# A change to a kernel

A Trainium2 kernel in raw Bass for eight cores. Each change is traced through the code before it is run; then its result is given, and at the end why.

## The inputs

From the reference program:

~~~python
kernel_name = 'mk_seq_postln_d1_jaxref_1024_a2efdd'
def setup_inputs(seed: int = 0):
    np.random.seed(seed)
    _w = jnp.asarray
    def _L0_attn_setup():
        import jax, jax.numpy as jnp
        import numpy as np
        B, T, D, H = (64, 512, 1024, 1024)
        key = jax.random.key(seed)
        k1, k2, k3 = jax.random.split(key, 3)
        scale = 0.02
        return {'x': jax.random.normal(k1, (B, T, D), dtype=jnp.float32), 'Wi': jax.random.normal(k2, (H, D), dtype=jnp.float32) * scale, 'bi': jnp.zeros((H,), dtype=jnp.float32), 'Wh': jax.random.normal(k3, (H, H), dtype=jnp.float32) * scale, 'bh': jnp.zeros((H,), dtype=jnp.float32)}
    _L0_attn_in = _L0_attn_setup()
    def _L0_ffn_setup():
        import jax, jax.numpy as jnp
        import numpy as np
        TOP_K = 4
        N_GROUP = 4
        TOPK_GROUP = 2
        ROUTED_SCALING = 1.0
        def _route(x_flat, gate_weight, e_bias):
            T = x_flat.shape[0]
            E = gate_weight.shape[0]
            logits = jnp.einsum('th,eh->te', x_flat, gate_weight)
            scores = jax.nn.sigmoid(logits)
            scores_for_choice = scores + e_bias[None, :]
            grp = scores_for_choice.reshape(T, N_GROUP, E // N_GROUP)
            top2, _ = jax.lax.top_k(grp, 2)
            group_scores = top2.sum(axis=-1)
            _, group_idx = jax.lax.top_k(group_scores, TOPK_GROUP)
            group_mask = jax.nn.one_hot(group_idx, N_GROUP, dtype=scores.dtype).sum(axis=1)
            score_mask = jnp.repeat(group_mask, E // N_GROUP, axis=1)
            tmp_scores = jnp.where(score_mask > 0, scores_for_choice, 0.0)
            _, topk_idx = jax.lax.top_k(tmp_scores, TOP_K)
            topk_weight = jnp.take_along_axis(scores, topk_idx, axis=1)
            denom = topk_weight.sum(axis=-1, keepdims=True) + 1e-20
            topk_weight = topk_weight / denom * ROUTED_SCALING
            return (topk_idx, topk_weight)
        key = jax.random.key(seed)
        k1, k2, k3, k4, k5 = jax.random.split(key, 5)
        B, S, H, I, E = (1, 2048, 1024, 512, 16)
        hidden_states = jax.random.normal(k1, (B, S, H), dtype=jnp.float32)
        gate_weight = jax.random.normal(k2, (E, H), dtype=jnp.float32) * (1.0 / np.sqrt(H))
        e_bias = jnp.zeros((E,), dtype=jnp.float32)
        gate_proj = jax.random.normal(k3, (E, I, H), dtype=jnp.float32) * 0.02
        up_proj = jax.random.normal(k4, (E, I, H), dtype=jnp.float32) * 0.02
        down_proj = jax.random.normal(k5, (E, H, I), dtype=jnp.float32) * 0.02
        return {'hidden_states': hidden_states, 'gate_weight': gate_weight, 'e_bias': e_bias, 'gate_proj': gate_proj, 'up_proj': up_proj, 'down_proj': down_proj}
    _L0_ffn_in = _L0_ffn_setup()
    _d = {
        "L0_attn_x": _L0_attn_in["x"],
        "L0_attn_Wi": _L0_attn_in["Wi"],
        "L0_attn_bi": _L0_attn_in["bi"],
        "L0_attn_Wh": _L0_attn_in["Wh"],
        "L0_attn_bh": _L0_attn_in["bh"],
        "L0_ffn_gate_weight": _L0_ffn_in["gate_weight"],
        "L0_ffn_e_bias": _L0_ffn_in["e_bias"],
        "L0_ffn_gate_proj": _L0_ffn_in["gate_proj"],
        "L0_ffn_up_proj": _L0_ffn_in["up_proj"],
        "L0_ffn_down_proj": _L0_ffn_in["down_proj"],
    }
    _x0 = _d["L0_attn_x"]
    _d["L0_attn_x"] = jax.random.normal(jax.random.fold_in(jax.random.key(seed), 1), (8, 2048, 1024), dtype=_x0.dtype)
    del _x0
    return _d
~~~

## The kernel

This version passes the check below.

~~~python
import numpy as np
from contextlib import ExitStack
import concourse.bass as bass
import concourse.mybir as mybir
from concourse.bass_utils import run_bass_kernel_spmd
F32 = mybir.dt.float32
F16 = mybir.dt.float16
AF = mybir.ActivationFunctionType
OP = mybir.AluOpType
AX = mybir.AxisListType
D = 1024
T = 2048
NE = 16
II = 512
KC = D // 128
BIG = 65536.0
NT = 256
NTILE = T // NT
NSUB = T // 128
HR = 512
NP = 24
NS = 3
PSZ = 8192
FEAT = np.arange(D).reshape(4, 8, 32).transpose(1, 0, 2).reshape(D)
class Lane:
    def __init__(self, gen):
        self.gen = gen
        self.due = next(gen, None)
    def go(self, now):
        if self.due is None or self.due > now:
            return False
        self.due = next(self.gen, None)
        return True
def build_nc():
    nc = bass.Bass("TRN2", target_bir_lowering=False)
    x_fm = nc.dram_tensor("x_fm", [D, T], F32, kind="ExternalInput")
    wiT = nc.dram_tensor("wiT", [D, D], F32, kind="ExternalInput")
    whT = nc.dram_tensor("whT", [D, D], F32, kind="ExternalInput")
    b_in = nc.dram_tensor("b_in", [2, D], F32, kind="ExternalInput")
    gwT = nc.dram_tensor("gwT", [D, NE], F32, kind="ExternalInput")
    ebias = nc.dram_tensor("ebias", [1, NE], F32, kind="ExternalInput")
    moe_w = nc.dram_tensor("moe_w", [NP, 128, PSZ], F32, kind="ExternalInput")
    ident = nc.dram_tensor("ident", [128, 128], F16, kind="ExternalInput")
    invD_in = nc.dram_tensor("invD_in", [128, 128], F16, kind="ExternalInput")
    cidx_in = nc.dram_tensor("cidx_in", [128, 36], F32, kind="ExternalInput")
    w16 = nc.dram_tensor("w16", [NP, 128, PSZ], F16, kind="Internal")
    outT = nc.dram_tensor("outT", [D, T], F32, kind="ExternalOutput")
    es = ExitStack()
    with es:
        def sb(name, shape, dt):
            return es.enter_context(nc.sbuf_tensor(name, shape, dt))
        def psum(name):
            return es.enter_context(nc.psum_tensor(name, [128, 512], F32))
        def sem(name):
            return es.enter_context(nc.semaphore(name))
        id_sb = sb("id_sb", [128, 128], F16)
        invD_sb = sb("invD_sb", [128, 128], F16)
        cidx = sb("cidx", [128, 36], F32)
        eb_bc = sb("eb_bc", [128, NE], F32)
        gwT16 = sb("gwT16", [128, KC * NE], F16)
        bi_bc = sb("bi_bc", [128, 256], F32)
        bh_bc = sb("bh_bc", [128, 256], F32)
        warm = sb("warm", [128, 1], F32)
        mhalf = sb("mhalf", [128, 1], F32)
        wiT16 = sb("wiT16", [128, KC * D], F16)
        whT16 = sb("whT16", [128, KC * D], F16)
        x16 = [sb(f"x16_{i}", [128, KC * NT], F16) for i in range(2)]
        xi = [sb(f"xi{i}", [128, 256], F16) for i in range(2)]
        hist = sb("hist", [128, KC * HR], F16)
        h0 = sb("h0", [128, KC], F16)
        zt = [sb(f"zt{i}", [128, 128], F32) for i in range(2)]
        ru = [sb(f"ru{i}", [128, KC * NT], F32) for i in range(3)]
        u16 = [sb(f"u16_{i}", [128, KC * NT], F16) for i in range(2)]
        r16s = sb("r16s", [128, KC * 128], F16)
        r2s = sb("r2s", [128, KC * 128], F16)
        st_sb = sb("st_sb", [128, 256], F32)
        m2_sb = sb("m2_sb", [128, 128], F32)
        rs_sb = sb("rs_sb", [128, 128], F32)
        r16b = sb("r16b", [128, KC * NT], F16)
        r2b = sb("r2b", [128, KC * NT], F16)
        st2_sb = sb("st2_sb", [128, 512], F32)
        m22_sb = sb("m22_sb", [128, 256], F32)
        rs2_sb = sb("rs2_sb", [128, 256], F32)
        th_sb = sb("th_sb", [128, NE], F32)
        sc_sb = sb("sc_sb", [128, NE], F32)
        R = [sb(f"rtR{i}", [128, 16], F32) for i in range(4)]
        G = [sb(f"rtG{i}", [128, 4], F32) for i in range(3)]
        H = [sb(f"rtH{i}", [128, 1], F32) for i in range(2)]
        comb16 = sb("comb16", [128, NE], F16)
        wbc = [sb(f"wbc{i}", [128, NE * NT], F16) for i in range(2)]
        s1 = [sb(f"s1_{i}", [128, NT], F32) for i in range(4)]
        s1w = [sb(f"s1w{i}", [128, NT], F32) for i in range(4)]
        act16 = sb("act16", [128, 64 * NT], F16)
        wsl = [sb(f"wsl{i}", [128, PSZ], F16) for i in range(NS)]
        zp = [psum(f"z{i}") for i in range(2)]
        xps = psum("xps")
        mps = psum("mps")
        pp = [psum(f"pp{i}") for i in range(4)]
        s_cst, s_wi, s_wh, s_gw, s_bias = sem("cst"), sem("wi"), sem("wh"), sem("gw"), sem("bias")
        s_x16 = [sem(f"x16l{i}") for i in range(2)]
        s_xl = [sem(f"xl{i}") for i in range(2)]
        s_cast = [sem(f"cast{i}") for i in range(NP)]
        s_wl = [sem(f"wl{i}") for i in range(NS)]
        s_h0, s_z, s_ta, s_tb, s_ha, s_hb = sem("h0r"), sem("z"), sem("ta"), sem("tb"), sem("ha"), sem("hb")
        s_xp, s_xi = sem("xp"), sem("xi")
        s_m, s_mev = sem("m"), sem("mev")
        s_pr, s_r2 = sem("pr"), sem("r2")
        s_vc, s_rs, s_sub, s_un, s_u16, s_cb = sem("vc"), sem("rs"), sem("sub"), sem("un"), sem("u16r"), sem("cb")
        s_gu, s_sl, s_sw, s_act, s_dn, s_y = sem("gu"), sem("sl"), sem("sw"), sem("act"), sem("dn"), sem("y")
        s_var, s_var2 = sem("var"), sem("var2")
        s_p2, s_rs2, s_sub2, s_o, s_out = sem("p2"), sem("rs2"), sem("sub2"), sem("o"), sem("out")
        def cols(t, cc, n, lo, w, width):
            return bass.AP(t, cc * width + lo, [[t.shape[1], 128], [width, n], [1, w]])
        def rep(t, n, lo, w):
            return bass.AP(t, lo, [[t.shape[1], 128], [0, n], [1, w]])
        def h_chunk(t, b):
            if t == 0:
                return bass.AP(h0, b, [[KC, 128], [0, 32]])
            return bass.AP(hist, b * HR + (t - 1) % HR, [[KC * HR, 128], [0, 32]])
        unit_at, dn_at, st_at, lg_at, wb_at, ln2_at = {}, {}, {}, {}, {}, {}
        m_of = {}
        span = {}
        with nc.Block() as blk:
            @blk.tensor
            def _(te):
                def xi_mm(n, kc):
                    j = n // 8
                    for g in range(4):
                        mi = te.matmul(out=xps[32 * g:32 * g + 32, 0:256],
                                       lhsT=x16[j % 2][:, kc * NT + 32 * (n % 8): kc * NT + 32 * (n % 8) + 32],
                                       rhs=wiT16[:, kc * D + 256 * g: kc * D + 256 * (g + 1)],
                                       start=(kc == 0), stop=(kc == KC - 1),
                                       tile_position=(0, 32 * g), skip_group_check=True)
                        if kc == 0 and g == 0 and n > 0:
                            mi._wait_ge(s_xi, n)
                    if kc == KC - 1:
                        mi.then_inc(s_xp, 1)
                def inject(t):
                    for g in range(4):
                        mi = te.matmul(out=zp[t % 2][32 * g:32 * g + 32, 0:256],
                                       lhsT=bass.AP(id_sb, 32 * g + t % 32, [[128, 128], [0, 32]]),
                                       rhs=xi[(t // 32) % 2][:, :],
                                       start=True, stop=False, tile_position=(0, 32 * g),
                                       skip_group_check=True)
                        if t % 32 == 0 and g == 0:
                            mi._wait_ge(s_xi, t // 32 + 1)
                now = 0
                def moe():
                    for k in range(NTILE):
                        for q in range(64):
                            e, ic = divmod(q, 4)
                            n = NP * k + e
                            for half in range(2):
                                for kc in range(KC):
                                    yield (NT * (k + 1) + L_TILE if q == 0 and half == 0 and kc == 0 else 0)
                                    if half == 0 and kc == 0:
                                        if q == 0:
                                            te.wait_ge(s_u16, 4 * (k + 1))
                                        if ic == 0:
                                            te.wait_ge(s_wl[n % NS], 16 * (n // NS + 1))
                                    mi = te.matmul(out=pp[q % 4][:, NT * half:NT * (half + 1)],
                                                   lhsT=wsl[n % NS][:, 4096 * half + II * kc + 128 * ic:
                                                                    4096 * half + II * kc + 128 * (ic + 1)],
                                                   rhs=u16[k % 2][:, NT * kc:NT * (kc + 1)],
                                                   start=(kc == 0), stop=(kc == KC - 1), skip_group_check=True)
                                    if half == 0 and kc == 0:
                                        if q >= 4:
                                            mi._wait_ge(s_act, 64 * k + q - 3)
                                        elif k > 0:
                                            mi._wait_ge(s_y, 8 * (k - 1) + 5 + q)
                            mi.then_inc(s_gu, 1)
                            unit_at[k, q] = now
                        for h in range(KC):
                            n = NP * k + 16 + h
                            for i in range(64):
                                yield 0
                                if i == 0:
                                    te.wait_ge(s_wl[n % NS], 16 * (n // NS + 1))
                                mi = te.matmul(out=pp[h % 4][:, 0:NT], lhsT=wsl[n % NS][:, 128 * i:128 * (i + 1)],
                                               rhs=act16[:, NT * i:NT * (i + 1)],
                                               start=(i == 0), stop=(i == 63), skip_group_check=True)
                                if h == 0 and i == 0:
                                    mi._wait_ge(s_act, 64 * k + 61)
                                elif h == 0 and i >= 61:
                                    mi._wait_ge(s_act, 64 * k + i + 1)
                                elif h >= 4 and i == 0:
                                    mi._wait_ge(s_y, 8 * k + h - 3)
                                elif h >= 1 and i == 0:
                                    mi._wait_ge(s_act, 64 * k + 61 + h)
                            mi.then_inc(s_dn, 1)
                            dn_at[k, h] = now
                def small():
                    m = 0
                    for k in range(NTILE):
                        for half in range(2):
                            j = 2 * k + half
                            s0 = 128 * (j + 1)
                            for kc in range(KC):
                                for src, lo in ((r16s, 0), (r2s, 128)):
                                    yield s0 + L_ST
                                    if kc == 0 and lo == 0:
                                        te.wait_ge(s_r2, j + 1)
                                    mi = te.matmul(out=mps[:, lo:lo + 128], lhsT=invD_sb[:, :],
                                                   rhs=src[:, 128 * kc:128 * (kc + 1)],
                                                   start=(kc == 0 and lo == 0), stop=(kc == KC - 1),
                                                   skip_group_check=True)
                                    if kc == 0 and lo == 0 and m > 0:
                                        mi._wait_ge(s_mev, m)
                            mi.then_inc(s_m, 1)
                            m_of["st", j] = m
                            m += 1
                            st_at[j] = now
                            for kc in range(KC):
                                yield s0 + L_LG
                                if kc == 0:
                                    te.wait_ge(s_u16, 2 * (j + 1))
                                mi = te.matmul(out=mps[:, 0:NE],
                                               lhsT=u16[k % 2][:, NT * kc + 128 * half: NT * kc + 128 * (half + 1)],
                                               rhs=gwT16[:, NE * kc:NE * (kc + 1)],
                                               start=(kc == 0), stop=(kc == KC - 1), skip_group_check=True)
                                if kc == 0:
                                    mi._wait_ge(s_mev, m)
                            mi.then_inc(s_m, 1)
                            m_of["lg", j] = m
                            m += 1
                            lg_at[j] = now
                            for w in range(4):
                                for i in range(4):
                                    yield s0 + L_WB + 2 * w
                                    if w == 0 and i == 0:
                                        te.wait_ge(s_cb, j + 1)
                                    mi = te.matmul(out=mps[:, 128 * i:128 * (i + 1)],
                                                   lhsT=bass.AP(comb16, 4 * w + i, [[NE, 128], [0, 128]]),
                                                   rhs=id_sb[:, :], start=True, stop=True, skip_group_check=True)
                                    if i == 0:
                                        mi._wait_ge(s_mev, m)
                                mi.then_inc(s_m, 1)
                                m_of["wb", j, w] = m
                                m += 1
                                wb_at[j, w] = now
                        if k > 0:
                            yield from ln2(k - 1, m, NT * (k + 1) + L_TILE + L_LN2)
                            m += 1
                    yield from ln2(NTILE - 1, m, 10 ** 6)
                def ln2(k, m, due):
                    for kc in range(KC):
                        for src, lo in ((r16b, 0), (r2b, NT)):
                            yield due
                            assert (k, KC - 1) in dn_at
                            if kc == 0 and lo == 0:
                                te.wait_ge(s_mev, m)
                            mi = te.matmul(out=mps[:, lo:lo + NT], lhsT=invD_sb[:, :],
                                           rhs=src[:, NT * kc:NT * (kc + 1)],
                                           start=(kc == 0 and lo == 0), stop=(kc == KC - 1), skip_group_check=True)
                            if lo == 0:
                                mi._wait_ge(s_p2, 8 * k + kc + 1)
                    mi.then_inc(s_m, 1)
                    m_of["st2", k] = m
                    ln2_at[k] = now
                te.wait_ge(s_cst, 16 * 12)
                te.wait_ge(s_wi, 16)
                for kc in range(KC):
                    if kc == 0:
                        te.wait_ge(s_x16[0], 16)
                    xi_mm(0, kc)
                te.wait_ge(s_wh, 16)
                te.wait_ge(s_gw, 16)
                te.wait_ge(s_h0, 1)
                inject(0)
                main, side = Lane(moe()), Lane(small())
                room = 0.0
                while now < T or main.due is not None or side.due is not None:
                    if now < T:
                        t = now
                        for b in range(KC):
                            for g in range(4):
                                mi = te.matmul(out=zp[t % 2][32 * g:32 * g + 32, 0:256],
                                               lhsT=h_chunk(t, b),
                                               rhs=whT16[:, b * D + 256 * g: b * D + 256 * (g + 1)],
                                               start=False, stop=(b == KC - 1), tile_position=(0, 32 * g),
                                               skip_group_check=True)
                                if t > 0 and b == 0 and g == 0:
                                    mi._wait_ge(s_ha, t)
                                if t > 0 and b == 4 and g == 0:
                                    mi._wait_ge(s_hb, t)
                        mi.then_inc(s_z, 1)
                        if t + 1 < T:
                            inject(t + 1)
                        n = t // 32 + 1
                        if n < T // 32 and 8 <= t % 32 < 16:
                            if n % 8 == 0 and t % 32 == 8:
                                te.wait_ge(s_x16[(n // 8) % 2], 16 * (n // 16 + 1))
                            xi_mm(n, t % 32 - 8)
                    room += FILL if now < T else FILL_END
                    while room > 0:
                        if side.go(now):
                            room -= 0.5
                        elif main.go(now):
                            room -= 1.0
                        else:
                            room = 0.0
                    if main.due is None and side.due == 10 ** 6:
                        while side.due is not None:
                            side.go(10 ** 6)
                    now += 1
                span["steps"] = now
            @blk.scalar
            def _(sc):
                def silu():
                    for k in range(NTILE):
                        for q in range(64):
                            yield unit_at[k, q] + 1
                            sc.activation(out=s1[q % 4][:, :], in_=pp[q % 4][:, 0:NT],
                                          func=AF.Silu)._wait_ge(s_gu, 64 * k + q + 1).then_inc(s_sl, 1)
                def evac():
                    for k in range(NTILE):
                        for half in range(2):
                            j = 2 * k + half
                            yield st_at[j] + 1
                            sc.activation(out=st_sb[:, :], in_=mps[:, 0:256], func=AF.Copy
                                          )._wait_ge(s_m, m_of["st", j] + 1).then_inc(s_mev, 1)
                            for p in range(2):
                                yield lg_at[j] - 4 + 2 * p
                                sc.activation(out=cols(u16[k % 2], 4 * p, 4, 128 * half, 128, NT),
                                              in_=cols(ru[k % 3], 4 * p, 4, 128 * half, 128, NT),
                                              func=AF.Copy)._wait_ge(s_un, 2 * j + p + 1).then_inc(s_u16, 1)
                            yield lg_at[j] + 1
                            sc.activation(out=th_sb[:, :], in_=mps[:, 0:NE], func=AF.Tanh, scale=0.5
                                          )._wait_ge(s_m, m_of["lg", j] + 1).then_inc(s_mev, 1)
                            for w in range(4):
                                yield wb_at[j, w] + 1
                                sc.activation(out=cols(wbc[k % 2], 4 * w, 4, 128 * half, 128, NT),
                                              in_=mps[:, :].rearrange("p (e t) -> p e t", e=4),
                                              func=AF.Copy)._wait_ge(s_m, m_of["wb", j, w] + 1).then_inc(s_mev, 1)
                        if k > 0:
                            yield from evac2(k - 1)
                    yield from evac2(NTILE - 1)
                def evac2(k):
                    yield ln2_at[k] + 1
                    sc.activation(out=st2_sb[:, :], in_=mps[:, :], func=AF.Copy
                                  )._wait_ge(s_m, m_of["st2", k] + 1).then_inc(s_mev, 1)
                sc.activation(out=warm[:, :], in_=warm[:, :], func=AF.Silu)._wait_ge(s_h0, 1)
                main, side = Lane(silu()), Lane(evac())
                now = 0
                while now < T or main.due is not None or side.due is not None:
                    if now < T:
                        t = now
                        sc.activation(out=bass.AP(hist, t % HR, [[KC * HR, 128], [HR, 4]]),
                                      in_=bass.AP(zt[0], 0, [[128, 128], [32, 4]]),
                                      func=AF.Tanh)._wait_ge(s_ta, t + 1).then_inc(s_ha, 1)
                        sc.activation(out=bass.AP(hist, 4 * HR + t % HR, [[KC * HR, 128], [HR, 4]]),
                                      in_=bass.AP(zt[1], 0, [[128, 128], [32, 4]]),
                                      func=AF.Tanh)._wait_ge(s_tb, t + 1).then_inc(s_hb, 1)
                        main.go(now) or side.go(now)
                    else:
                        main.go(now)
                        side.go(now)
                    now += 1
            @blk.vector
            def _(v):
                vc = 0
                def xi_out():
                    for n in range(1, T // 32):
                        yield 32 * (n - 1) + 17
                        v.tensor_tensor(out=xi[n % 2][:, :], in0=xps[:, 0:256], in1=bi_bc[:, :],
                                        op=OP.add)._wait_ge(s_xp, n + 1).then_inc(s_xi, 1)
                def moe():
                    for k in range(NTILE):
                        for q in range(64):
                            yield unit_at[k, q] + 2
                            v.tensor_tensor(out=act16[:, NT * q:NT * (q + 1)], in0=pp[q % 4][:, NT:2 * NT],
                                            in1=s1w[q % 4][:, :], op=OP.mult
                                            )._wait_ge(s_sw, 64 * k + q + 1).then_inc(s_act, 1)
                        for h in range(KC):
                            yield dn_at[k, h] + 1
                            v.tensor_tensor(out=ru[k % 3][:, NT * h:NT * (h + 1)], in0=pp[h % 4][:, 0:NT],
                                            in1=ru[k % 3][:, NT * h:NT * (h + 1)], op=OP.add
                                            )._wait_ge(s_dn, 8 * k + h + 1).then_inc(s_y, 1)
                def ln1():
                    for k in range(NTILE):
                        for half in range(2):
                            j = 2 * k + half
                            yield st_at[j] + 2
                            v.tensor_tensor(out=m2_sb[:, :], in0=st_sb[:, 0:128], in1=st_sb[:, 0:128], op=OP.mult
                                            )._wait_ge(s_mev, m_of["st", j] + 1).then_inc(s_vc, 1)
                            tick()
                            v.scalar_tensor_tensor(out=m2_sb[:, :], in0=st_sb[:, 128:256], scalar=1e-5, in1=m2_sb[:, :],
                                                   op0=OP.add, op1=OP.subtract
                                            )._wait_ge(s_vc, vc).then_inc(s_var, 1)
                            for p in range(2):
                                yield 0
                                a = cols(ru[k % 3], 4 * p, 4, 128 * half, 128, NT)
                                v.tensor_tensor(out=a, in0=a, in1=rep(st_sb, 4, 0, 128),
                                                op=OP.subtract).then_inc(s_sub, 1)
                            for p in range(2):
                                yield 0
                                a = cols(ru[k % 3], 4 * p, 4, 128 * half, 128, NT)
                                if p == 0:
                                    v.wait_ge(s_rs, j + 1)
                                v.tensor_tensor(out=a, in0=a, in1=rep(rs_sb, 4, 0, 128),
                                                op=OP.mult)._wait_ge(s_sub, 2 * j + p + 1).then_inc(s_un, 1)
                            yield lg_at[j] + 2
                            yield from route(j)
                def tick():
                    nonlocal vc
                    vc += 1
                def route(j):
                    def done(i):
                        i._wait_ge(s_vc, vc).then_inc(s_vc, 1)
                        tick()
                    cj, cg, ce = cidx[:, 0:16], cidx[:, 16:20], cidx[:, 20:36]
                    by4 = lambda t: bass.AP(t, 0, [[16, 128], [4, 4], [1, 4]])
                    spread = lambda t: bass.AP(t, 0, [[4, 128], [1, 4], [0, 4]])
                    tt, ts, stt, red = v.tensor_tensor, v.tensor_scalar, v.scalar_tensor_tensor, v.tensor_reduce
                    v.wait_ge(s_mev, m_of["lg", j] + 1)
                    done(ts(out=sc_sb[:, :], in0=th_sb[:, :], scalar1=0.5, scalar2=0.5, op0=OP.mult, op1=OP.add))
                    done(tt(out=R[0][:, :], in0=sc_sb[:, :], in1=eb_bc[:, :], op=OP.add))
                    done(red(out=G[0][:, :], in_=by4(R[0]), axis=AX.X, op=OP.max))
                    done(tt(out=by4(R[1]), in0=by4(R[0]), in1=spread(G[0]), op=OP.is_equal))
                    yield 0
                    done(tt(out=R[1][:, :], in0=R[1][:, :], in1=cj, op=OP.mult))
                    done(red(out=G[1][:, :], in_=by4(R[1]), axis=AX.X, op=OP.min))
                    done(tt(out=by4(R[1]), in0=cj.rearrange("p (g i) -> p g i", g=4), in1=spread(G[1]), op=OP.is_equal))
                    done(stt(out=R[1][:, :], in0=R[1][:, :], scalar=-BIG, in1=R[0][:, :], op0=OP.mult, op1=OP.add))
                    yield 0
                    done(red(out=G[1][:, :], in_=by4(R[1]), axis=AX.X, op=OP.max))
                    done(tt(out=G[0][:, :], in0=G[0][:, :], in1=G[1][:, :], op=OP.add))
                    done(red(out=H[0][:, :], in_=G[0][:, :], axis=AX.X, op=OP.max))
                    done(stt(out=G[1][:, :], in0=G[0][:, :], scalar=H[0][:, 0:1], in1=cg, op0=OP.is_equal, op1=OP.mult))
                    yield 0
                    done(red(out=H[0][:, :], in_=G[1][:, :], axis=AX.X, op=OP.min))
                    done(ts(out=G[1][:, :], in0=cg, scalar1=H[0][:, 0:1], scalar2=None, op0=OP.is_equal))
                    done(stt(out=G[0][:, :], in0=G[1][:, :], scalar=-BIG, in1=G[0][:, :], op0=OP.mult, op1=OP.add))
                    done(red(out=H[0][:, :], in_=G[0][:, :], axis=AX.X, op=OP.max))
                    yield 0
                    done(stt(out=G[2][:, :], in0=G[0][:, :], scalar=H[0][:, 0:1], in1=cg, op0=OP.is_equal, op1=OP.mult))
                    done(red(out=H[0][:, :], in_=G[2][:, :], axis=AX.X, op=OP.min))
                    done(stt(out=G[1][:, :], in0=cg, scalar=H[0][:, 0:1], in1=G[1][:, :], op0=OP.is_equal, op1=OP.add))
                    done(tt(out=by4(R[0]), in0=by4(R[0]), in1=spread(G[1]), op=OP.mult))
                    yield 0
                    for pick in range(4):
                        src = R[0] if pick == 0 else R[1]
                        done(red(out=H[0][:, :], in_=src[:, :], axis=AX.X, op=OP.max))
                        done(stt(out=R[2][:, :], in0=src[:, :], scalar=H[0][:, 0:1], in1=ce,
                                 op0=OP.is_equal, op1=OP.mult))
                        done(red(out=H[0][:, :], in_=R[2][:, :], axis=AX.X, op=OP.min))
                        done(ts(out=R[2][:, :], in0=ce, scalar1=H[0][:, 0:1], scalar2=-BIG,
                                op0=OP.is_equal, op1=OP.mult))
                        done(tt(out=R[1][:, :], in0=src[:, :], in1=R[2][:, :], op=OP.add))
                        yield 0
                    done(tt(out=R[2][:, :], in0=R[1][:, :], in1=R[0][:, :], op=OP.is_lt))
                    done(tt(out=R[2][:, :], in0=R[2][:, :], in1=sc_sb[:, :], op=OP.mult))
                    done(red(out=H[0][:, :], in_=R[2][:, :], axis=AX.X, op=OP.add))
                    yield 0
                    done(ts(out=H[0][:, :], in0=H[0][:, :], scalar1=1e-20, scalar2=None, op0=OP.add))
                    done(v.reciprocal(out=H[1][:, :], in_=H[0][:, :]))
                    ts(out=comb16[:, :], in0=R[2][:, :], scalar1=H[1][:, 0:1], scalar2=None,
                       op0=OP.mult)._wait_ge(s_vc, vc).then_inc(s_cb, 1)
                def ln2():
                    for k in range(NTILE):
                        yield ln2_at[k] + 2
                        v.tensor_tensor(out=m22_sb[:, :], in0=st2_sb[:, 0:NT], in1=st2_sb[:, 0:NT], op=OP.mult
                                        )._wait_ge(s_mev, m_of["st2", k] + 1).then_inc(s_vc, 1)
                        tick()
                        v.scalar_tensor_tensor(out=m22_sb[:, :], in0=st2_sb[:, NT:2 * NT], scalar=1e-5, in1=m22_sb[:, :],
                                               op0=OP.add, op1=OP.subtract
                                        )._wait_ge(s_vc, vc).then_inc(s_var2, 1)
                        for p in range(4):
                            yield 0
                            a = cols(ru[k % 3], 2 * p, 2, 0, NT, NT)
                            v.tensor_tensor(out=a, in0=a, in1=rep(st2_sb, 2, 0, NT),
                                            op=OP.subtract).then_inc(s_sub2, 1)
                        for p in range(4):
                            yield 0
                            a = cols(ru[k % 3], 2 * p, 2, 0, NT, NT)
                            if p == 0:
                                v.wait_ge(s_rs2, k + 1)
                            v.tensor_tensor(out=a, in0=a, in1=rep(rs2_sb, 2, 0, NT),
                                            op=OP.mult)._wait_ge(s_sub2, 4 * k + p + 1).then_inc(s_o, 1)
                v.memset(warm[:], 0.0)
                v.memset(h0[:], 0.0).then_inc(s_h0, 1)
                v.wait_ge(s_cst, 16 * 12)
                v.tensor_tensor(out=bi_bc[:], in0=bi_bc[:, :], in1=bh_bc[:, :], op=OP.add).then_inc(s_bias, 1)
                v.wait_ge(s_bias, 1)
                v.tensor_tensor(out=xi[0][:, :], in0=xps[:, 0:256], in1=bi_bc[:, :],
                                op=OP.add)._wait_ge(s_xp, 1).then_inc(s_xi, 1)
                xil, main, side, fin = Lane(xi_out()), Lane(moe()), Lane(ln1()), Lane(ln2())
                now = 0
                while now < T or main.due is not None or side.due is not None or fin.due is not None:
                    if now < T:
                        t = now
                        v.transpose(out=zt[0][:, :], in_=zp[t % 2][:, 0:128])._wait_ge(s_z, t + 1).then_inc(s_ta, 1)
                        v.transpose(out=zt[1][:, :], in_=zp[t % 2][:, 128:256]).then_inc(s_tb, 1)
                        main.go(now) or xil.go(now) or side.go(now) or fin.go(now)
                    else:
                        main.go(now)
                        side.go(now)
                        fin.go(now)
                    now += 1
            @blk.gpsimd
            def _(gp):
                x_v = x_fm[:].rearrange("(c p) t -> p c t", p=128)
                def load_x16(j):
                    gp.dma_start(out=x16[j % 2][:].rearrange("p (c t) -> p c t", c=KC),
                                 in_=x_v[:, :, NT * j:NT * (j + 1)]).then_inc(s_x16[j % 2], 16)
                def load_x(j):
                    k, half = divmod(j, 2)
                    if k >= 3 and half == 0:
                        gp.wait_ge(s_out, 16 * (k - 2))
                    gp.dma_start(out=cols(ru[k % 3], 0, KC, 128 * half, 128, NT),
                                 in_=x_v[:, :, 128 * j:128 * (j + 1)]).then_inc(s_xl[j % 2], 16)
                def resid():
                    for j in range(NSUB):
                        k, half = divmod(j, 2)
                        a = cols(ru[k % 3], 0, KC, 128 * half, 128, NT)
                        yield 128 * (j + 1)
                        gp.wait_ge(s_xl[j % 2], 16 * (j // 2 + 1))
                        gp.wait_ge(s_ha, 128 * (j + 1))
                        gp.tensor_tensor(out=a, in0=a, in1=cols(hist, 0, KC, (128 * j) % HR, 128, HR),
                                         op=OP.add)._wait_ge(s_hb, 128 * (j + 1)).then_inc(s_pr, 1)
                        yield 0
                        gp.tensor_copy(out=r16s[:, :].rearrange("p (c t) -> p c t", c=KC), in_=a
                                       )._wait_ge(s_pr, j + 1)
                        yield 0
                        gp.tensor_tensor(out=r2s[:, :].rearrange("p (c t) -> p c t", c=KC), in0=a, in1=a,
                                         op=OP.mult).then_inc(s_r2, 1)
                        yield 0
                        if j + 1 < NSUB:
                            load_x(j + 1)
                        if half == 1 and k + 2 < NTILE:
                            gp.wait_ge(s_xp, 8 * k + 8)
                            load_x16(k + 2)
                        yield st_at[j] + 3
                        gp.tensor_tensor(out=rs_sb[:, :], in0=m2_sb[:, :], in1=rep(mhalf, 128, 0, 1),
                                         op=OP.pow)._wait_ge(s_var, j + 1).then_inc(s_rs, 1)
                def moe():
                    for k in range(NTILE):
                        for q in range(64):
                            e = q // 4
                            yield unit_at[k, q] + 1
                            gp.tensor_tensor(out=s1w[q % 4][:, :], in0=s1[q % 4][:, :],
                                             in1=wbc[k % 2][:, NT * e:NT * (e + 1)], op=OP.mult
                                             )._wait_ge(s_sl, 64 * k + q + 1).then_inc(s_sw, 1)
                        for h in range(KC):
                            yield dn_at[k, h] + 1
                            a = ru[k % 3][:, NT * h:NT * (h + 1)]
                            gp.tensor_copy(out=r16b[:, NT * h:NT * (h + 1)], in_=a)._wait_ge(s_y, 8 * k + h + 1)
                            gp.tensor_tensor(out=r2b[:, NT * h:NT * (h + 1)], in0=a, in1=a,
                                             op=OP.mult).then_inc(s_p2, 1)
                def scale2():
                    for k in range(NTILE):
                        yield ln2_at[k] + 3
                        gp.tensor_tensor(out=rs2_sb[:, :], in0=m22_sb[:, :], in1=rep(mhalf, NT, 0, 1),
                                         op=OP.pow)._wait_ge(s_var2, k + 1).then_inc(s_rs2, 1)
                gp.memset(mhalf[:], -0.5)
                load_x16(0)
                gp.dma_start(out=wiT16[:].rearrange("p (c n) -> p c n", c=KC),
                             in_=wiT[:].rearrange("(c p) n -> p c n", p=128)).then_inc(s_wi, 16)
                gp.dma_start(out=whT16[:].rearrange("p (c n) -> p c n", c=KC),
                             in_=whT[:].rearrange("(c p) n -> p c n", p=128)).then_inc(s_wh, 16)
                gp.dma_start(out=gwT16[:].rearrange("p (c n) -> p c n", c=KC),
                             in_=gwT[:].rearrange("(c p) n -> p c n", p=128)).then_inc(s_gw, 16)
                load_x(0)
                load_x16(1)
                for i in range(NP):
                    gp.dma_start(out=w16[i], in_=moe_w[i]).then_inc(s_cast[i], 16)
                main, side, fin = Lane(moe()), Lane(resid()), Lane(scale2())
                now = 0
                while main.due is not None or side.due is not None or fin.due is not None:
                    main.go(now)
                    side.go(now)
                    fin.go(now)
                    now += 1
            @blk.sync
            def _(sync):
                out_v = outT[:].rearrange("(c p) t -> p c t", p=128)
                def store(k):
                    sync.wait_ge(s_o, 4 * (k + 1))
                    sync.dma_start(out=out_v[:, :, NT * k:NT * (k + 1)],
                                   in_=ru[k % 3][:].rearrange("p (c t) -> p c t", c=KC)).then_inc(s_out, 16)
                for dst, srcap in ((id_sb, ident), (invD_sb, invD_in), (cidx, cidx_in)):
                    sync.dma_start(out=dst[:], in_=srcap[:]).then_inc(s_cst, 16)
                sync.dma_start(out=eb_bc[:], in_=bass.AP(ebias, 0, [[0, 128], [1, NE]])).then_inc(s_cst, 16)
                for g in range(4):
                    for row, dst in ((0, bi_bc), (1, bh_bc)):
                        sync.dma_start(out=dst[32 * g:32 * (g + 1), :],
                                       in_=bass.AP(b_in, row * D + 256 * g, [[0, 32], [1, 256]])
                                       ).then_inc(s_cst, 16)
                for n in range(NP * NTILE):
                    k, i = divmod(n, NP)
                    if k == 0:
                        sync.wait_ge(s_cast[i], 16)
                    if n >= NS:
                        k0, i0 = divmod(n - NS, NP)
                        if i0 < 16:
                            sync.wait_ge(s_gu, 64 * k0 + 4 * (i0 + 1))
                        else:
                            sync.wait_ge(s_dn, 8 * k0 + i0 - 15)
                    sync.dma_start(out=wsl[n % NS][:, :], in_=w16[i]).then_inc(s_wl[n % NS], 16)
                    if k > 0 and i == 12:
                        store(k - 1)
                store(NTILE - 1)
                sync.wait_ge(s_out, 16 * NTILE)
    return nc
L_ST = 8
L_LG = 24
L_WB = 48
L_TILE = 60
L_LN2 = 24
FILL = 6.25
FILL_END = 16.0
def _host_consts():
    p16 = np.arange(16)
    row = np.concatenate([p16 % 4 - BIG, np.arange(4) - BIG, p16 - BIG]).astype(np.float32)
    return dict(ident=np.eye(128, dtype=np.float16),
                invD_in=np.full((128, 128), 1.0 / D, np.float16),
                cidx_in=np.ascontiguousarray(np.tile(row, (128, 1))))
def kernel(L0_attn_x, L0_attn_Wi, L0_attn_bi, L0_attn_Wh, L0_attn_bh,
           L0_ffn_gate_weight, L0_ffn_e_bias, L0_ffn_gate_proj, L0_ffn_up_proj,
           L0_ffn_down_proj):
    x = np.asarray(L0_attn_x, np.float32)
    gp = np.asarray(L0_ffn_gate_proj, np.float32)[:, :, FEAT]
    up = np.asarray(L0_ffn_up_proj, np.float32)[:, :, FEAT]
    dp = np.asarray(L0_ffn_down_proj, np.float32)[:, FEAT, :]
    moe_w = np.empty((NP, 128, PSZ), np.float32)
    for half, w in ((0, gp), (1, up)):
        moe_w[:16, :, 4096 * half:4096 * (half + 1)] = (
            w.reshape(NE, II, KC, 128).transpose(0, 3, 2, 1).reshape(NE, 128, KC * II))
    moe_w[16:] = dp.reshape(NE, KC, 128, 4, 128).transpose(1, 4, 0, 3, 2).reshape(KC, 128, PSZ)
    shared = dict(
        wiT=np.ascontiguousarray(np.asarray(L0_attn_Wi, np.float32).T[FEAT]),
        whT=np.ascontiguousarray(np.asarray(L0_attn_Wh, np.float32).T[FEAT]),
        b_in=np.ascontiguousarray(np.stack([np.asarray(L0_attn_bi, np.float32),
                                            np.asarray(L0_attn_bh, np.float32)])),
        gwT=np.ascontiguousarray(np.asarray(L0_ffn_gate_weight, np.float32).T[FEAT]),
        ebias=np.ascontiguousarray(np.asarray(L0_ffn_e_bias, np.float32)[None, :]),
        moe_w=moe_w,
        **_host_consts(),
    )
    try:
        from concourse.compiler_utils import get_compiler_flags, set_compiler_flags
        set_compiler_flags([f.replace("--enable-ldw-opt=false", "--enable-ldw-opt=true")
                            for f in get_compiler_flags()])
    except Exception:
        pass
    nc = build_nc()
    in_maps = [dict(x_fm=np.ascontiguousarray(x[c].T[FEAT]), **shared) for c in range(8)]
    res = run_bass_kernel_spmd(nc, in_maps, core_ids=list(range(8)))
    out = np.empty((8, T, D), np.float32)
    for c in range(8):
        out[c][:, FEAT] = res.results[c]["outT"].T
    return out
~~~

## The check

Each version is built for the chip and then run in the instruction-level simulator with its race detector on. The run must end, and the outputs must be finite and agree with the reference within bounds. A version can fail by a data race, a semaphore race, a deadlock, NaN or inf, wrong values, a read of memory that it has not written, or a refusal by the build. The simulator fills memory that was never written with NaN and refuses most reads of bytes that still belong to an earlier tile. The race detector takes semaphore waits and drains, with what follows from them, as order. Queue order serves between TensorE's matmuls and transposes, except in the row-tile case below; on another engine it does not order a compute instruction's write after an earlier compute instruction's read, whatever the distance. It also counts as data races, when nothing orders them, two engines on one PSUM bank and 32-partition quadrant, reads included; two matmuls from different row tiles of one tiling mode into one bank and quadrant; and two Pool instructions in which different Q7 cores both read or both write the same 16 partitions, the cores being counted from each operand's start partition. A wait on an engine's compute instruction covers its earlier compute instructions. Most reads of SBUF or PSUM bytes last written under another tensor's name are refused, padding included.

## Change 1, to the kernel above

~~~diff
--- before.py
+++ after.py
@@ -5,6 +5,7 @@
 from concourse.bass_utils import run_bass_kernel_spmd
 F32 = mybir.dt.float32
 F16 = mybir.dt.float16
+I32 = mybir.dt.int32
 AF = mybir.ActivationFunctionType
 OP = mybir.AluOpType
 AX = mybir.AxisListType
@@ -61,7 +62,6 @@
         bi_bc = sb("bi_bc", [128, 256], F32)
         bh_bc = sb("bh_bc", [128, 256], F32)
         warm = sb("warm", [128, 1], F32)
-        mhalf = sb("mhalf", [128, 1], F32)
         wiT16 = sb("wiT16", [128, KC * D], F16)
         whT16 = sb("whT16", [128, KC * D], F16)
         x16 = [sb(f"x16_{i}", [128, KC * NT], F16) for i in range(2)]
@@ -107,7 +107,6 @@
         s_pr, s_r2 = sem("pr"), sem("r2")
         s_vc, s_rs, s_sub, s_un, s_u16, s_cb = sem("vc"), sem("rs"), sem("sub"), sem("un"), sem("u16r"), sem("cb")
         s_gu, s_sl, s_sw, s_act, s_dn, s_y = sem("gu"), sem("sl"), sem("sw"), sem("act"), sem("dn"), sem("y")
-        s_var, s_var2 = sem("var"), sem("var2")
         s_p2, s_rs2, s_sub2, s_o, s_out = sem("p2"), sem("rs2"), sem("sub2"), sem("o"), sem("out")
         def cols(t, cc, n, lo, w, width):
             return bass.AP(t, cc * width + lo, [[t.shape[1], 128], [width, n], [1, w]])
@@ -386,7 +385,9 @@
                             tick()
                             v.scalar_tensor_tensor(out=m2_sb[:, :], in0=st_sb[:, 128:256], scalar=1e-5, in1=m2_sb[:, :],
                                                    op0=OP.add, op1=OP.subtract
-                                            )._wait_ge(s_vc, vc).then_inc(s_var, 1)
+                                            )._wait_ge(s_vc, vc).then_inc(s_vc, 1)
+                            tick()
+                            yield from rsqrt(m2_sb, rs_sb, st_sb[:, 128:256], s_rs, 3)
                             for p in range(2):
                                 yield 0
                                 a = cols(ru[k % 3], 4 * p, 4, 128 * half, 128, NT)
@@ -404,6 +405,30 @@
                 def tick():
                     nonlocal vc
                     vc += 1
+                def rsqrt(var, y, w, s_last, per):
+                    def done(i):
+                        i._wait_ge(s_vc, vc).then_inc(s_vc, 1)
+                        tick()
+                    vi, yi = var[:, :].bitcast(I32), y[:, :].bitcast(I32)
+                    yield 0
+                    done(v.tensor_scalar(out=yi, in0=vi, scalar1=1, scalar2=None, op0=OP.logical_shift_right))
+                    done(v.tensor_scalar(out=yi, in0=yi, scalar1=-1.0, scalar2=1597463007.0, op0=OP.mult, op1=OP.add))
+                    if per < 3:
+                        yield 0
+                    done(v.tensor_scalar(out=var[:, :], in0=var[:, :], scalar1=-0.5, scalar2=None, op0=OP.mult))
+                    for it in range(3):
+                        if per == 3:
+                            yield 0
+                        done(v.tensor_tensor(out=w, in0=y[:, :], in1=y[:, :], op=OP.mult))
+                        if per < 3:
+                            yield 0
+                        done(v.tensor_tensor(out=w, in0=w, in1=var[:, :], op=OP.mult))
+                        z = v.scalar_tensor_tensor(out=y[:, :], in0=w, scalar=1.5, in1=y[:, :],
+                                                   op0=OP.add, op1=OP.mult)
+                        if it < 2:
+                            done(z)
+                        else:
+                            z._wait_ge(s_vc, vc).then_inc(s_last, 1)
                 def route(j):
                     def done(i):
                         i._wait_ge(s_vc, vc).then_inc(s_vc, 1)
@@ -464,7 +489,9 @@
                         tick()
                         v.scalar_tensor_tensor(out=m22_sb[:, :], in0=st2_sb[:, NT:2 * NT], scalar=1e-5, in1=m22_sb[:, :],
                                                op0=OP.add, op1=OP.subtract
-                                        )._wait_ge(s_vc, vc).then_inc(s_var2, 1)
+                                        )._wait_ge(s_vc, vc).then_inc(s_vc, 1)
+                        tick()
+                        yield from rsqrt(m22_sb, rs2_sb, st2_sb[:, NT:2 * NT], s_rs2, 2)
                         for p in range(4):
                             yield 0
                             a = cols(ru[k % 3], 2 * p, 2, 0, NT, NT)
@@ -530,9 +557,6 @@
                         if half == 1 and k + 2 < NTILE:
                             gp.wait_ge(s_xp, 8 * k + 8)
                             load_x16(k + 2)
-                        yield st_at[j] + 3
-                        gp.tensor_tensor(out=rs_sb[:, :], in0=m2_sb[:, :], in1=rep(mhalf, 128, 0, 1),
-                                         op=OP.pow)._wait_ge(s_var, j + 1).then_inc(s_rs, 1)
                 def moe():
                     for k in range(NTILE):
                         for q in range(64):
@@ -547,12 +571,12 @@
                             gp.tensor_copy(out=r16b[:, NT * h:NT * (h + 1)], in_=a)._wait_ge(s_y, 8 * k + h + 1)
                             gp.tensor_tensor(out=r2b[:, NT * h:NT * (h + 1)], in0=a, in1=a,
                                              op=OP.mult).then_inc(s_p2, 1)
-                def scale2():
-                    for k in range(NTILE):
-                        yield ln2_at[k] + 3
-                        gp.tensor_tensor(out=rs2_sb[:, :], in0=m22_sb[:, :], in1=rep(mhalf, NT, 0, 1),
-                                         op=OP.pow)._wait_ge(s_var2, k + 1).then_inc(s_rs2, 1)
-                gp.memset(mhalf[:], -0.5)
+                def casts():
+                    for i in range(NP):
+                        yield CAST_EVERY * i
+                        if i > 0:
+                            gp.wait_ge(s_ha, CAST_EVERY * i)
+                        gp.dma_start(out=w16[i], in_=moe_w[i]).then_inc(s_cast[i], 16)
                 load_x16(0)
                 gp.dma_start(out=wiT16[:].rearrange("p (c n) -> p c n", c=KC),
                              in_=wiT[:].rearrange("(c p) n -> p c n", p=128)).then_inc(s_wi, 16)
@@ -562,9 +586,7 @@
                              in_=gwT[:].rearrange("(c p) n -> p c n", p=128)).then_inc(s_gw, 16)
                 load_x(0)
                 load_x16(1)
-                for i in range(NP):
-                    gp.dma_start(out=w16[i], in_=moe_w[i]).then_inc(s_cast[i], 16)
-                main, side, fin = Lane(moe()), Lane(resid()), Lane(scale2())
+                main, side, fin = Lane(moe()), Lane(resid()), Lane(casts())
                 now = 0
                 while main.due is not None or side.due is not None or fin.due is not None:
                     main.go(now)
@@ -603,10 +625,11 @@
                 sync.wait_ge(s_out, 16 * NTILE)
     return nc
 L_ST = 8
-L_LG = 24
-L_WB = 48
-L_TILE = 60
+L_LG = 36
+L_WB = 62
+L_TILE = 74
 L_LN2 = 24
+CAST_EVERY = 18
 FILL = 6.25
 FILL_END = 16.0
 def _host_consts():
~~~

### Trace

**Step 1. Hunks in order.**
- `I32` is added.
- `mhalf` and the semaphores `s_var`, `s_var2` go.
- `ln1`: the variance instruction now increments `s_vc`, then `rsqrt(m2_sb, rs_sb, st_sb[:, 128:256], s_rs, 3)` runs on Vector.
- New `rsqrt`: shift, magic subtraction, three Newton rounds over var, y and w.
- `ln2`: the same with `m22_sb`, `rs2_sb`, `st2_sb[:, 256:512]`, `s_rs2`.
- `resid` and `scale2` lose their Pool `pow` with the waits on `s_var` and `s_var2`; the `mhalf` memset goes.
- `casts` becomes a Pool lane: cast i is due at 18*i behind `s_ha >= 18*i`.
- `L_LG` 24→36, `L_WB` 48→62, `L_TILE` 60→74.

**Step 2. Names.** Do any readers of `mhalf`, `s_var` or `s_var2` remain? The only ones were the two `pow` instructions and the memset, all removed. `rs_sb` and `rs2_sb` are written first by the shift, under their own names through `bitcast`, before any read of y.

**Step 3. Arithmetic.** For v=2, bits 0x40000000 shift to 0x20000000 = 536870912. The next instruction gives 1597463007 - 536870912 ≈ 1060592095, rounded by fp32 to tens of units, which as bits is about 0.7. var becomes -v/2; w = y*y, w = w*var, y = (w+1.5)*y. That is y(1.5 - v y²/2), the right Newton step. A seed good to a few percent is at fp32 level after three rounds. v is a variance of order one plus 1e-5, so the sign bit is clear.

**Step 4. Legality.** The shift has int32 on both sides and integer immediate 1; the Trainium skill's page on scalar operands and raw-bit mode says shifts are exact on the 32-bit lane with a raw immediate. The arithmetic pair is a separate instruction, so the kinds are not mixed. All operands are SBUF, partition 0, 4-byte aligned. Builder code for `bitcast` is not printed.

**Step 5. Chain inside rsqrt.** Does each instruction see its predecessor? `done` waits `s_vc >= vc`, with `vc` counting every increment issued so far. `ln1`, `ln2` and `route` share that count in issue order, even when lanes interleave between yields. The final z waits on `vc` and increments `s_last`. The multiplies follow `v.wait_ge(s_rs, j + 1)`; that value comes only from z of sub-tile j. No other increment meets it.

**Step 6. Overwriting st_sb.** w destroys columns 128:256, previously read by the variance instruction, which the `s_vc` wait covers. The subtraction reads only 0:128. ACT's next write of `st_sb` comes after its u16 copies, which waited `s_un >= 2j+2`, hence after z. For `st2_sb`, the next ACT write waits `s_m`, behind `s_p2`, behind `s_y` of the next tile; those Vector adds are issued after ln2 of the previous tile (about offset 126 against over 240). Columns 0:256 are untouched by w.

**Step 7. Overwriting rs_sb and rs2_sb.** Is the shift ordered after the previous multiplies that read them, given queue order does not serve? For rs_sb, the first instruction waited `s_mev` of st j+1, after ACT waited `s_un`. For rs2_sb, the shift waits `s_vc`, including the m22 increment issued after the old multiplies; waiting on an instruction covers its earlier ones. m2 and m22 were last read before z, and z was waited on.

**Step 8. Waits removed from Pool: r16s, r2s.** Pool rewrites `r16s` for j+1; PE's st j matmuls must have read it. Previously `s_var >= j+1` said so. Now Pool waits `s_ha >= 128*(j+2)`. On ACT the st j evacuation, which waited on `s_m`, is issued near step 128(j+1)+10, well before the tanh of step 128(j+2)-1. So that wait covers the reads. For j=0: evacuation near 138, wait for 256.

**Step 9. r16b, r2b.** `s_var2` formerly ordered ln2(k)'s matmuls before Pool's rewrite for k+1. Now the copy waits `s_y >= 8(k+1)+h+1`, which follows `s_dn` from PE. ln2(k) is due at 256(k+2)+98, while dn(k+1,0) comes near 256(k+2)+74+164+10, later in the PE queue, where matmuls complete in program order. In the tail, with fill 16, ln2(6) is near 2048+98 and dn(7,0) near 2048+142. Ordered too.

**Step 10. Vector schedule, deadlock.** PE at step t may wait only for lane work Vector has issued by step t. st_at is about s0+9, so ln1 starts at about s0+11. Up to `s_un` it needs 1+4+4 = 9 turns. Units finish every 16/6.25 = 2.56 steps, leaving about 60% of turns: done near s0+27. ACT's copies wait at lg_at-4, about s0+33. Route takes 11 turns from about s0+39, ending near s0+58, against `s_cb` at s0+62; that gap grew from 24 to 26 steps. Evacuation turns of wb keep their two-step spacing, and at 6.25 matmuls a step two units cannot end in consecutive steps.

**Step 11. ln2 lane.** It now needs 14 turns, from about offset 102 to 126 with the side lane idle until about 139. `store(k-1)` is met on sync after 40 units, about offset 176. Moe work per tile is 1536/6.25 + 48/6.25 ≈ 253.5 steps, below 256, so `assert (k, KC - 1) in dn_at` holds: finish near +72, ln2 at +98.

**Step 12. Casts.** Cast 23 is due at 414, waiting for `s_ha` 414. Moe starts at 256+74 = 330 and needs `w16[16]` near 494. resid waits at 128, 256 and 384 in consistent order, so no cycle forms. Each `s_cast[i]` is still incremented once before sync reads `w16[i]`.

**Step 13. Weighing.** No fault was found. The riskiest change is the lost Pool wait before rewriting `r16s`, closed by `gp.wait_ge(s_ha, 128 * (j + 1))` with ACT's order; next are the Vector turns before `s_cb`, and the int32 instructions, whose builder handling is unseen. The forecast is a pass.

Verdict before the run: it passes the check (chance of passing: 81 in 100).

### Result

The version passed the check. It also gave the right result on a Trainium2 chip.

## Why change 1 passed

A near version deadlocked:

~~~text
DeadlockException: Deadlock detected!
simulate(): machine quiescent with 67 timeline(s) still parked — deadlock:
  core 0 I-100729: parked on SemWait { wait: SyncWait { sync_type: semaphore, id: 154, ant_name: Some("gu"), wait_mode: sem_ge_imm, wait_value: Some(36), wait_reg: None }, receive_overhead_ns: 0 }
  core 0 I-15789: parked on SemWait { wait: SyncWait { sync_type: semaphore, id: 140, ant_name: Some("ha"), wait_mode: sem_ge_imm, wait_value: Some(406), wait_reg: None }, receive_overhead_ns: 29 }
~~~

From that version to this one:

~~~diff
--- before.py
+++ after.py
@@ -626,7 +626,7 @@
     return nc
 L_ST = 8
-L_LG = 24
-L_WB = 48
-L_TILE = 60
+L_LG = 36
+L_WB = 62
+L_TILE = 74
 L_LN2 = 24
 CAST_EVERY = 18
~~~

The riskiest place is the in-order lanes. ACT's u16 copy, `yield lg_at[j] - 4 + 2 * p`, waits on `s_un` and holds up all later tanhs. Vector's `s_un` now comes behind `rsqrt`: the first increment is on the eighth lane turn, where the old `pow` version needed four. `L_LG = 36` gives those turns room.

In the near version, with `L_LG = 24`, sub-tile j=2 (s0 = 384) has `lg_at` 408, so the first copy is due at step 404. `s_ha` then stays at 405, which fits the parked wait `ha` 406: it is PE's at step 406, since Pool waits on `s_ha` only for multiples of 18 and 128. The parked `gu` 36 is likely sync's slot wait, a consequence.

Vector starts `ln1` at about 395 and can go only through step 405, since step 406's transposes need `s_z`. Of those 11 turns the MoE lane takes about four and `xi_out` one (due at step 401), which leaves about six of the eight needed. Sub-tiles 0 and 1 met no MoE work, which started at 316.

With 36 the copy is due at 416: about 13 free turns by 417. The rule is the code's: a lane instruction may wait only for work another engine issues without needing a later step. The message does not name the blocked ACT copy.

The trace in hindsight. Step 10 decided it: nine turns to the last `s_un`, about 60% free, done near s0+27, against copies from about s0+32. The near run shows that margin was essential: at 24 the first copy would fall at s0+20. The pass settles the doubts in step 4 about `bitcast` and the int32 operands, and steps 8 and 9 on the removed Pool waits. The chip result was also right. The trace did not count the `xi_out` turn at s0+17, which the margin absorbs.

To carry over. When work moves onto an in-order engine inside a step-locked recurrence, count the lane turns left after higher-priority lanes, and compare them with the step at which another engine's blocking wait is placed.
